# A change to a kernel

A Trainium2 kernel in Tile. Each change is traced through the code before it is run; then its result is given, and at the end why.

## The inputs

From the reference program:

~~~python
kernel_name = 'mk_xattn_ffn_d2_seqx_r8_87b434'
~~~

The reference program's inputs, by name, type and shape:

~~~text
x: float32 [32, 64, 512]
ctx_4096: float32 [32, 64, 512]
L0_xattn_Wq: float32 [512, 4096]
L0_xattn_bq: float32 [4096]
L0_xattn_Wkv: float32 [512, 2048]
L0_xattn_bkv: float32 [2048]
L0_xattn_Wo: float32 [4096, 512]
L0_xattn_bo: float32 [512]
L0_ffn_gate_w: float32 [512, 8]
L0_ffn_up_w: float32 [512, 1024]
L0_ffn_down_w: float32 [1024, 512]
L0_ffn_fc1_w: float32 [512, 256]
L0_ffn_fc2_w: float32 [256, 512]
L0_ffn_expert_w: float32 [256, 256]
L0_ffn_ln_gamma: float32 [512]
L0_ffn_ln_beta: float32 [512]
L1_xattn_wq: float32 [512, 512]
L1_xattn_wk: float32 [128, 512]
L1_xattn_wv: float32 [128, 512]
L1_xattn_wo: float32 [512, 512]
L1_xattn_ln_w: float32 [512]
L1_ffn_W_gate: float32 [512, 8]
L1_ffn_b_gate: float32 [8]
L1_ffn_W_e: float32 [8, 512, 512]
L1_ffn_b_e: float32 [8, 512]
~~~

## The kernel

This version passes the check below. Parts that the changes do not touch are left out, as marked.

~~~python
import math
from contextlib import ExitStack
import concourse.bass as bass
import concourse.tile as tile
from concourse import mybir
from concourse.masks import make_identity
from concourse._compat import with_exitstack
F32 = mybir.dt.float32
I32 = mybir.dt.int32
AF = mybir.ActivationFunctionType
ALU = mybir.AluOpType
AX = mybir.AxisListType
PSUM = bass.MemoryType.PSUM
P = 128
T = 2048
HID = 512
KT = HID // P
CH = 512
NC = T // CH
TT = CH // P
NG = 8
NE = 8
EPS = 1e-5
@with_exitstack
def layers(ctx: ExitStack, tc: tile.TileContext, a: dict, out: bass.AP):
    nc = tc.nc
    nc.scalar.preload_act_table_set("natural_log_exp_and_others")
    const = ctx.enter_context(tc.tile_pool(name="const", bufs=1))
    xpool = ctx.enter_context(tc.tile_pool(name="xres", bufs=1))
    work = ctx.enter_context(tc.tile_pool(name="work", bufs=2))
    small = ctx.enter_context(tc.tile_pool(name="small", bufs=4))
    banks = ExitStack()
    pools = {"psum": banks.enter_context(tc.tile_pool(name="psum", bufs=2, space=PSUM))}
    dram = ctx.enter_context(tc.tile_pool(name="dram", bufs=1, space=bass.MemoryType.DRAM))
    arena = xpool.tile([P, NE, KT, HID], F32, tag="arena", name="arena")
    cells = arena.rearrange("p e k n -> p (e k n)")
    def quarters(at, n):
        return cells[:, at : at + n * 512].rearrange("p (i k n) -> p i k n", k=2, n=256)
    rows_q = [quarters(0, 7), quarters(3584, 7)]
    ctx_q = [
        cells[:, at : at + KT * CH].rearrange("p (k n) -> p k n", k=KT) for at in (7168, 9216)
    ]
    wq_sums, wo_sums, o_sums = (quarters(at, 3) for at in (11264, 12800, 14336))
    up_sums = [quarters(at, 3) for at in (7168, 8704)]
    down_sums = [quarters(at, 3) for at in (0, 1536)]
    row_sums, hid_sums = quarters(3072, 4), [quarters(at, 3) for at in (11264, 12800)]
    gamma, beta = cells[:, 10240:10752], cells[:, 10752:11264]
    ctxT = [
        cells[:, at : at + KT * CH].rearrange("p (k n) -> p k n", k=KT)
        for at in (14336, 5120, 7168, 11264)
    ]
    mix_slots = [cells[:, 10240 + 512 * i : 10752 + 512 * i] for i in range(4)]
    route_rows, route_T = arena[:, 7], arena[:, 6]
    def t8(name):
        return work.tile([P, 4, 512], F32, tag="t8", name=name, bufs=4)
    def t4(name):
        return work.tile([P, 2, 512], F32, tag="t4", name=name, bufs=3)
    def t2(name):
        return work.tile([P, 512], F32, tag="t2", name=name, bufs=7)
    def ps_mm(name):
        return pools["psum"].tile(
            [P, 512], F32, tag="mm", name=name, bufs=pools.get("mm", 4)
        )
    def ps_sc(name):
        return pools["psum"].tile([P, 512], F32, tag="sc", name=name, bufs=2)
    def ps_sc2(name):
        return pools["psum"].tile([P, 2, 512], F32, tag="sc2", name=name, bufs=2)
    def ps_tr(name):
        return pools["psum"].tile([P, 512], F32, tag="tr", name=name, bufs=2)
    def accumulate(ps, pairs):
        for i, (lhsT, rhs) in enumerate(pairs):
            nc.tensor.matmul(ps, lhsT, rhs, start=(i == 0), stop=(i == len(pairs) - 1))
    def pin(ins):
        return tc.keep_in_program_order(ins)
    def accumulate_next(ps, pairs):
        for i, (lhsT, rhs) in enumerate(pairs):
            pin(
                nc.tensor.matmul(ps, lhsT, rhs, start=(i == 0), stop=(i == len(pairs) - 1))
            )
    weights = xpool.tile([P, 2, 5120], F32, tag="weights", name="weights")
    def rows(ap):
        return ap.rearrange("(k p) n -> p k n", p=P)
    def part(w, at, k, n):
        return w[:, at : at + k * n].rearrange("p (k n) -> p k n", k=k)
    def load_attn0(g, slot):
        w = weights[:, slot]
        wq, wk = part(w, 0, KT, 512), part(w, 2048, KT, P)
        wv, wo = part(w, 2560, KT, P), part(w, 3072, 4, HID)
        nc.sync.dma_start(wk, rows(a["Wkv"][:, g * P : (g + 1) * P]))
        nc.sync.dma_start(wq, rows(a["Wq"][:, g * 512 : (g + 1) * 512]))
        nc.sync.dma_start(wv, rows(a["Wkv"][:, (NG + g) * P : (NG + g + 1) * P]))
        nc.sync.dma_start(wo, rows(a["Wo"][g * 512 : (g + 1) * 512, :]))
        return wq, wk, wv, wo
    def load_up():
        w = weights[:, 0]
        up, latent = part(w, 0, KT, 1024), part(w, 4096, KT, 256)
        nc.sync.dma_start(up, rows(a["up_w"]))
        return up, latent
# ... lines 99 to 118 left out
    def load_down():
        w = weights[:, 1]
        down, fc2 = part(w, 0, 8, HID), part(w, 4096, 2, HID)
        nc.sync.dma_start(down, rows(a["down_w"]))
        nc.sync.dma_start(fc2, rows(a["fc2_w"]))
        return down, fc2
    def load_attn1():
        w = weights.rearrange("p i n -> p (i n)")
        kT = [w[:, i : i + CH] for i in (0, 512, 1024, 5632)]
        vb = [part(w, i, 8, P) for i in (1536, 2560, 3584, 4608)]
        wq, wo = part(w, 6144, KT, HID), part(w, 8192, 4, HID)
        wkv = t4("w_kv")
        wk, wv = (wkv[:, i, :].rearrange("p (k n) -> p k n", k=KT) for i in range(2))
        nc.sync.dma_start(wk, rows(a["wk1"]))
        nc.sync.dma_start(wv, rows(a["wv1"]))
        nc.sync.dma_start(wq, rows(a["wq1"]))
        nc.sync.dma_start(wo, rows(a["wo1"]))
        return wq, wk, wv, wo, kT, vb
    def load_experts(es):
        for e in es:
            nc.sync.dma_start(arena[:, e], rows(a["W_e"][e]))
    X = xpool.tile([P, NC * TT, HID], F32, tag="x", name="x")
    xs = [X[:, i, :] for i in range(NC * TT)]
    def load_ctx(c, dst):
        nc.sync.dma_start(dst, rows(a["ctxT"][:, c * CH : (c + 1) * CH]))
# ... lines 144 to 150 left out
    def constant(name, shape, src):
        t = const.tile(shape, F32, tag=name, name=name)
        nc.gpsimd.dma_start(t, src)
        return t
    def gate_columns(name, src):
        t = const.tile([P, KT, 32], F32, tag=name, name=name)
        nc.gpsimd.memset(t, 0.0)
        nc.gpsimd.dma_start(t[:, :, 0:NE], rows(src))
        return t
    ident = const.tile([P, P], F32, tag="ident", name="ident")
# ... lines 161 to 168 left out
    head_mask = const.tile([P, NG], F32, tag="head_mask", name="head_mask")
# ... lines 170 to 172 left out
        base=0, pattern=[[-16, NG]], channel_multiplier=1,
# ... lines 174 to 176 left out
        base=15, pattern=[[16, NG]], channel_multiplier=-1,
    )
    odd_mask = const.tile([P, 2], F32, tag="odd_mask", name="odd_mask")
# ... lines 180 to 182 left out
    pair_mask = const.tile([P, 32], F32, tag="pair_mask", name="pair_mask")
# ... lines 184 to 186 left out
    earlier = const.tile([P, NE, NE], F32, tag="earlier", name="earlier")
# ... lines 188 to 190 left out
        base=0, pattern=[[1, NE], [-1, NE]], channel_multiplier=0,
    )
    before = const.tile([P, P], F32, tag="before", name="before")
    nc.gpsimd.memset(before, 1.0)
    nc.gpsimd.affine_select(
        out=before, in_=before, compare_op=ALU.is_gt, fill=0.0,
        base=0, pattern=[[1, P]], channel_multiplier=-1,
    )
    ones = const.tile([P, P], F32, tag="ones", name="ones")
    nc.gpsimd.memset(ones, 1.0)
    steps = const.tile([P, 64], F32, tag="steps", name="steps")
    nc.gpsimd.iota(
        steps, pattern=[[1, 64]], base=0, channel_multiplier=0,
        allow_small_or_imprecise_dtypes=True,
    )
    GROUPS = [range(0, NC - 1), range(NC - 1, NC)]
    CAP = [len(cs) * CH for cs in GROUPS]
    NB = [2 * cap // P + NE - 1 for cap in CAP]
    xg = [dram.tile([NE * cap, HID], F32, name=f"xg{i}") for i, cap in enumerate(CAP)]
    yg = [dram.tile([nb * P, HID], F32, name=f"yg{i}") for i, nb in enumerate(NB)]
    start_row = const.tile([P, 2, NE], F32, tag="start_row", name="start_row")
    for i, cap in enumerate(CAP):
        nc.gpsimd.iota(
            start_row[:, i, :], pattern=[[cap, NE]], base=0, channel_multiplier=0,
            allow_small_or_imprecise_dtypes=True,
        )
    zero = const.tile([P, P], F32, tag="zero", name="zero")
    nc.gpsimd.memset(zero, 0.0)
    clearings = ([], [])
    waits = mybir.DependencyInfo(mybir.DependencyClass.Sync, mybir.DependencyReason.DATA)
    def clear_lists(e):
        for i, cap in enumerate(CAP):
            ins = nc.sync.dma_start(
                xg[i][e * cap : (e + 1) * cap, :].rearrange("(p m) (k n) -> p (m k) n", p=P, n=P),
                zero[:, None, :].broadcast_to([P, cap // P * KT, P]),
            )
            clearings[i].append(ins.ins)
    def gate_parts(gate, features, ps, name):
        for k in range(KT):
            rhs = features(k)
            rows32 = ps[32 * k : 32 * k + 32, :]
            if len(rhs.shape) == 3:
                rows32 = rows32.rearrange("p (i n) -> p i n", i=rhs.shape[1])
            pin(
                nc.tensor.matmul(
                    rows32, gate[:, k, :], rhs, start=True, stop=True, tile_position=(0, 32 * k)
                )
            )
        parts = t2(f"gp_{name}")
        nc.scalar.copy(parts, ps)
        return parts
    def gate_sums(parts, ps, name):
        for t in range(TT):
            s = slice(t * P, (t + 1) * P)
            pin(nc.tensor.transpose(ps[:, s], parts[:, s], ident))
        logits = small.tile([P, TT, NE], F32, tag="lg", name=f"lgs_{name}")
        pin(
            nc.vector.tensor_reduce(
                logits, ps.rearrange("p (t k e) -> p t e k", t=TT, k=KT)[:, :, 0:NE, :],
                AX.X, ALU.add,
            )
        )
        return logits
    def inv_sqrt(v, name):
        y = small.tile(v.shape, F32, tag="rsqrt", name=f"rs_{name}")
# ... lines 256 to 258 left out
        half = small.tile(v.shape, F32, tag="half", name=f"hf_{name}")
        nc.vector.tensor_scalar(half, v, -0.5, None, ALU.mult)
        u = small.tile(v.shape, F32, tag="newton", name=f"nw_{name}")
        for _ in range(3):
# ... lines 263 to 266 left out
    def row_stats(tiles, name, rms=False):
        mv = small.tile([P, len(tiles), 2], F32, tag="mv", name=f"mv_{name}")
        for t, x in enumerate(tiles):
            st = small.tile([P, 6], F32, tag="bnst", name=f"st_{name}_{t}")
            nc.vector.bn_stats(st, x)
            nc.vector.bn_aggr(mv[:, t, :], st)
        v = small.tile([P, len(tiles)], F32, tag="var", name=f"v_{name}")
        if rms:
            nc.vector.tensor_scalar(
                v, mv[:, :, 1], 1.0 + EPS, EPS * EPS, ALU.mult, ALU.add
            )
        else:
            nc.vector.tensor_scalar(v, mv[:, :, 1], EPS, None, ALU.add)
        return mv, inv_sqrt(v, name)
    def softmax(dst, ps, scale, name):
        d3 = dst.rearrange("p (g m) -> p g m", g=8)
        p3 = ps.rearrange("p (g m) -> p g m", g=8)
        mx = small.tile([P, 8], F32, tag="mx", name=f"mx_{name}")
        nc.vector.tensor_reduce(mx, p3, AX.X, ALU.max)
        nc.vector.tensor_tensor(d3, p3, mx[:, :, None].broadcast_to([P, 8, 64]), ALU.subtract)
        nc.scalar.activation(dst, dst, AF.Exp, scale=scale)
        sm = small.tile([P, 8], F32, tag="sm", name=f"sm_{name}")
        nc.vector.tensor_reduce(sm, d3, AX.X, ALU.add)
        rs = small.tile([P, 8], F32, tag="rs", name=f"rs_{name}")
        nc.vector.reciprocal(rs, sm)
        nc.vector.tensor_tensor(d3, d3, rs[:, :, None].broadcast_to([P, 8, 64]), ALU.mult)
    def chunk_stats(c, name, rms=False):
        return row_stats(xs[c * TT : (c + 1) * TT], name, rms)
    def q_heads(qT, h):
        v = qT.rearrange("p a (b n) -> p (a b) n", n=P)
        return v[:, (h // 2) * 8 : (h // 2) * 8 + 8, (h % 2) * 64 : (h % 2) * 64 + 64]
    def q_pair(qT, p, b):
        return qT.rearrange("p a (b n) -> p (a b) n", n=P)[:, p * 8 + b, :]
    def add_to_x(i, ps):
        nc.vector.tensor_tensor(xs[i], ps, xs[i], ALU.add)
    def left_sums(engine, a11, a12, a21, a22, sums):
        s1, s2, s4 = (sums[:, i] for i in range(3))
        engine.tensor_tensor(s1, a21, a22, ALU.add)
        engine.tensor_tensor(s2, s1, a11, ALU.subtract)
        engine.tensor_tensor(a21, a11, a21, ALU.subtract)
        engine.tensor_tensor(s4, a12, s2, ALU.subtract)
        return {"11": a11, "12": a12, "22": a22, "1": s1, "2": s2, "3": a21, "4": s4}
    def right_sums(engine, b11, b12, b21, b22, sums, t3=None):
        t1, t2, t4 = (sums[:, i] for i in range(3))
        t3 = b12 if t3 is None else t3
        engine.tensor_tensor(t1, b12, b11, ALU.subtract)
        engine.tensor_tensor(t2, b22, t1, ALU.subtract)
        engine.tensor_tensor(t3, b22, b12, ALU.subtract)
        engine.tensor_tensor(t4, b21, t2, ALU.subtract)
        return {"11": b11, "21": b21, "22": b22, "1": t1, "2": t2, "3": t3, "4": t4}
    def quarter(ps, pairs, first=True):
        ps = ps.rearrange("p (m n) -> p m n", m=2)
        for m in range(2):
# ... lines 320 to 329 left out
    def w_quarters(w):
        return [w[:, 2 * i : 2 * i + 2, j * 256 : (j + 1) * 256] for i in range(2) for j in range(2)]
# ... lines 332 to 353 left out
    def attn0_keys(g, c, w):
        n = f"a{g}_{c}"
        pk = ps_mm(f"pk_{n}")
        ct = ctx_q[c % 2]
        accumulate_next(pk, [(w[1][:, k, :], ct[:, k, :]) for k in range(KT)])
        kT = t2(f"kT_{n}")
        nc.scalar.activation(kT, pk, AF.Identity, bias=bkv[:, g : g + 1])
        return kT
    def attn0_values(g, c, w):
        n = f"a{g}_{c}"
        pv = ps_mm(f"pv_{n}")
        ct = ctx_q[c % 2]
        for t in range(TT):
            s = slice(t * P, (t + 1) * P)
            accumulate_next(pv[:, s], [(ct[:, k, s], w[2][:, k, :]) for k in range(KT)])
        v = t2(f"v_{n}")
        nc.vector.tensor_copy(v, pv)
        return v
# ... lines 372 to 377 left out
        def with_bias(ps, heads, name):
            u = t2(f"{name}_{n}")
            for m in range(2):
                nc.scalar.activation(
                    u[:, m * 256 : (m + 1) * 256], ps[:, m * 256 : (m + 1) * 256], AF.Identity,
                    bias=bq[:, 4 * g + 2 * heads + m : 4 * g + 2 * heads + m + 1],
                )
            return u
        def close(heads, half, ps, u):
            nc.vector.tensor_tensor(
                q5[:, heads, :, 4 * half : 4 * half + 4, :],
                ps.rearrange("p (m b q) -> p m b q", m=2, q=64),
                u.rearrange("p (m b q) -> p m b q", m=2, q=64),
                ALU.add,
            )
# ... lines 393 to 417 left out
    def attn0_scores(g, c, kT, qT):
        n = f"a{g}_{c}"
        at = t4(f"at_{n}")
        for p in range(2):
            sc = ps_sc(f"sc_{n}_{p}")
            for b in range(8):
                s = slice(b * 64, (b + 1) * 64)
                accumulate_next(sc[:, s], [(q_pair(qT, p, b), kT[:, s])])
            softmax(at[:, p, :], sc, 1.0 / math.sqrt(128), f"{n}_{p}")
        return at
    def attn0_turn(g, c, at):
        n = f"o{g}_{c}"
        atT = work.tile([P, TT, 2, P], F32, tag="t4", name=f"atT_{n}", bufs=3)
        for p in range(2):
            pt = ps_mm(f"pt_{n}_{p}").rearrange("p (t n) -> p t n", t=TT)
            for t in range(TT):
                pin(
                    nc.tensor.transpose(pt[:, t, :], at[:, p, t * P : (t + 1) * P], ident)
                )
            nc.scalar.copy(atT[:, :, p, :], pt)
        return atT
# ... lines 439 to 459 left out
        def add(tokens, half, ps):
            i = c * TT + 2 * tokens
            dst = X[:, i : i + 2, half * 256 : (half + 1) * 256]
            nc.vector.tensor_tensor(dst, ps.rearrange("p (m n) -> p m n", m=2), dst, ALU.add)
# ... lines 464 to 489 left out
    def open_visit(v):
        w = w_next
        k11, k12, k21, k22 = w_quarters(w[0])
        visits[v] = {"w": w, "q": left_sums(nc.gpsimd, k11, k21, k12, k22, wq_sums)}
# ... lines 494 to 499 left out
    for i in range(len(order) + 1):
# ... lines 501 to 513 left out
        for _ in range(3):
            next(q, None)
        for _ in range(2):
# ... lines 517 to 524 left out
        for _ in range(3):
# ... lines 526 to 528 left out
        if i % 2 == 0:
            if i > 0:
                visit["o"] = right_sums(nc.gpsimd, *w_quarters(visit["w"][3]), wo_sums)
            if i // 2 + 1 < len(visits):
                w_next = load_attn0(order[i + 2][1], (i // 2 + 1) % 2)
        else:
            if i // 2 + 1 < len(visits):
                open_visit(i // 2 + 1)
            else:
                nc.sync.dma_start(gamma, a["gamma"].broadcast_to([P, HID]))
                nc.sync.dma_start(beta, a["beta"].broadcast_to([P, HID]))
                up, latent = load_up()
                ups = []
                for j in range(2):
                    k11, k12, k21, k22 = w_quarters(up[:, :, j * 512 : (j + 1) * 512])
                    ups.append(left_sums(nc.gpsimd, k11, k21, k12, k22, up_sums[j]))
            if i % 4 == 1:
                clear_lists(i // 4)
        if i + 1 < len(order):
            cn, gn = order[i + 1]
            if cn not in rights:
                rights[cn] = attn0_in(cn)
            w = visits[(i + 1) // 2]["w"]
            kT, v = attn0_keys(gn, cn, w), attn0_values(gn, cn, w)
            if gn == NG - 1 and cn + 2 < NC:
                load_ctx(cn + 2, ctx_q[cn % 2])
    down, fc2 = load_down()
# ... lines 556 to 588 left out
    def ffn_route(c, parts):
        n = f"f{c}"
        logits = gate_sums(parts, ps_sc(f"lg_{n}"), n)
        top = small.tile([P, TT, NE], F32, tag="top", name=f"top_{n}")
        for t in range(TT):
            nc.vector.max(top[:, t, :], logits[:, t, :])
        rw = small.tile([P, TT], F32, tag="rw", name=f"rw_{n}")
        nc.vector.tensor_tensor(rw, top[:, :, 0], top[:, :, 1], ALU.add)
        return rw
# ... lines 598 to 610 left out
    def ffn_up(c, right):
        hs = [t8(f"hs_f{c}_{j}").rearrange("p i (k n) -> p i k n", k=2) for j in range(2)]
        def half(j):
            n, left = f"f{c}_{j}", ups[j]
            def keep(ps, name):
                u = t2(f"{name}_{n}")
                nc.scalar.copy(u, ps)
                return u
            def close(block, ps, u):
                h = hs[j][:, block].rearrange("p k n -> p (k n)")
                nc.vector.tensor_tensor(h, ps, u, ALU.add)
                nc.scalar.activation(h, h, AF.Relu)
                nc.gpsimd.tensor_tensor(h, h, h, ALU.mult)
# ... lines 624 to 649 left out
        for _ in range(7):
# ... lines 651 to 663 left out
        def both(left, right):
            return [(lefts[j][left], downs[j][right]) for j in range(2)]
        def add(tokens, half, ps):
            dst = s8[:, 2 * tokens : 2 * tokens + 2, half * 256 : (half + 1) * 256]
            nc.vector.tensor_tensor(dst, ps.rearrange("p (m n) -> p m n", m=2), dst, ALU.add)
# ... lines 669 to 715 left out
    pools["psum"] = banks.enter_context(tc.tile_pool(name="psum1", bufs=2, space=PSUM))
    pools["mm"] = 2
    key_slots = bo
    def attn1_keys(c):
        n = f"k{c}"
        pk = ps_mm(f"pk_{n}")
        accumulate_next(pk, [(wk1[:, k, :], ctxT[c][:, k, :]) for k in range(KT)])
        nc.scalar.copy(kT1[c], pk)
        pv = ps_mm(f"pv_{n}")
        for t in range(TT):
            s = slice(t * P, (t + 1) * P)
            accumulate_next(pv[:, s], [(ctxT[c][:, k, s], wv1[:, k, :]) for k in range(KT)])
        v, swapped = t2(f"v_{n}"), t2(f"vs_{n}")
        nc.scalar.copy(v, pv)
        nc.sync.dma_start(swapped[0:64, :], v[64:128, :])
        nc.sync.dma_start(swapped[64:128, :], v[0:64, :])
        return v, swapped
    def attn1_blocks(c, v, swapped):
        for r in range(2):
            half = slice(64 * r, 64 * r + 64)
            for i in range(2):
# ... lines 737 to 744 left out
                )
    def norm_row(c, t, stats, h, i=None):
        mv, rstd = stats
        i = t if i is None else i
        pin(
            nc.vector.tensor_scalar(
                h, xs[c * TT + t], mv[:, i, 0:1], rstd[:, i : i + 1], ALU.subtract, ALU.mult
            )
        )
    def turn_row(t, h, res, name):
        pt = ps_tr(f"pt_{name}_{t}").rearrange("p (k n) -> p k n", k=KT)
        for k in range(KT):
            pin(
                nc.tensor.transpose(pt[:, k, :], h[:, k * P : (k + 1) * P], ident)
            )
        nc.scalar.copy(res[:, :, t * P : (t + 1) * P], pt)
    def attn1_mask(c, b):
        i = (c * 8 + b) % 4
        kb = key_slots[:, i * P : (i + 1) * P]
        pin(
            nc.gpsimd.tensor_tensor(
                kb.rearrange("p (r m) -> p r m", r=2),
                kT1[c][:, None, b * 64 : (b + 1) * 64].broadcast_to([P, 2, 64]),
                odd_mask[:, :, None].broadcast_to([P, 2, 64]),
                ALU.mult,
            )
        )
        return kb
    def attn1_scores(c, b, qT, kb):
        n = f"b{c}_{b}"
        at = t4(f"at_{n}").rearrange("p u (i n) -> p (u i) n", i=2)
# ... lines 776 to 782 left out
        for u in range(2):
            s4 = sc[u][:, :, 0:256].rearrange("p i (g m) -> p i g m", m=64)
            a4 = at[:, 2 * u : 2 * u + 2, :].rearrange("p i (g m) -> p i g m", m=64)
            mx = small.tile([P, 2, 4], F32, tag="mx", name=f"mx_{n}_{u}")
# ... lines 787 to 807 left out
    def attn1_mix(c, b, atT, oT):
# ... lines 809 to 828 left out
        pin(
            nc.gpsimd.tensor_tensor(
                oT[:, :, (b % 2) * 64 : (b % 2) * 64 + 64],
                z.rearrange("p (j q) -> p j q", j=4), t.rearrange("p (j q) -> p j q", j=4),
                ALU.mult,
            )
        )
    def attn1_out(k, oT, halves):
        for i in halves:
            pp = ps_mm(f"pp_{k}_{i}")[:, 0:256]
            ss = slice(256 * i, 256 * i + 256)
            accumulate_next(pp, [(oT[:, j, :], wo1[:, j, ss]) for j in range(4)])
            x = xs[k][:, ss]
            nc.vector.tensor_tensor(x, pp, x, ALU.add)
    def attn1_queries(c, rT, qT, j, halves):
        for i in halves:
            pq = ps_mm(f"pq_b{c}_{j}_{i}")[:, 0:256]
            ss = slice(256 * i, 256 * i + 256)
            accumulate_next(
                pq, [(wq1[:, k, j * P : (j + 1) * P], rT[:, k, ss]) for k in range(KT)]
            )
            nc.scalar.copy(
                q_heads(qT, j)[:, 4 * i : 4 * i + 4], pq.rearrange("p (b q) -> p b q", q=64)
            )
    counts, slots = {}, {}
    def route_parts(c, fT):
        n = f"e{c}"
        return gate_parts(gate1, lambda k: fT[:, k, :], ps_tr(f"gp_{n}"), n)
    def route_keep(c, parts):
        n = f"e{c}"
        logits = gate_sums(parts, ps_tr(f"lg_{n}"), n)
        pin(
            nc.vector.tensor_tensor(
                logits, logits, b_gate[:, None, :].broadcast_to([P, TT, NE]), ALU.add
            )
        )
        rank = small.tile([P, TT, NE], F32, tag="rank", name=f"rank_{n}", bufs=2)
        shape = [P, TT, NE, NE]
        other = logits[:, :, None, :].broadcast_to(shape)
        own = logits[:, :, :, None].broadcast_to(shape)
        tmp = t2(f"cmp_{n}").rearrange("p (i t e f) -> p i t e f", i=2, t=TT, e=NE)
# ... lines 870 to 879 left out
        keep = small.tile([P, TT, NE], F32, tag="keep", name=f"keep_{n}")
        pin(nc.vector.tensor_scalar(keep, rank, 1.5, None, ALU.is_lt))
        return keep
    def route_places(c, keep):
# ... lines 884 to 889 left out
        tot = small.tile([P, 2, TT, NE], F32, tag="tot", name=f"tot_{n}", bufs=2)
        pin(nc.vector.tensor_copy(tot, cnt[:, 0:64].rearrange("p (i t e) -> p i t e", i=2, t=TT)))
        run = small.tile([P, TT + 1, NE], F32, tag="run", name=f"run_{n}", bufs=2)
        if i in counts:
            pin(nc.vector.tensor_copy(run[:, 0, :], counts[i]))
        else:
            pin(nc.vector.memset(run[:, 0, :], 0.0))
        for t in range(TT):
            pin(nc.vector.tensor_tensor(run[:, t + 1, :], run[:, t, :], tot[:, 1, t, :], ALU.add))
        counts[i] = run[:, TT, :]
        pos = small.tile([P, TT, NE], F32, tag="pos", name=f"pos_{n}")
        pin(nc.vector.tensor_tensor(pos, tot[:, 0], run[:, 0:TT, :], ALU.add))
        slots[c] = (pos, keep)
        return chosen(pos, keep, start_row[:, i, :], n)
    scatters = ([], [])
    def route_row(c, h, at, t, r):
        i = 0 if c in GROUPS[0] else 1
        ins = pin(
            nc.gpsimd.indirect_dma_start(
                out=xg[i],
                out_offset=bass.IndirectOffsetOnAxis(ap=at[:, r, t : t + 1], axis=0),
                in_=h[:, t, :],
                in_offset=None,
            )
        )
        for other in scatters[i]:
            tc.declare_no_dep(ins.ins, other, reason="rows of a list are distinct")
        for clearing in clearings[i]:
            tc.add_manual_dep(ins.ins, clearing.name, waits, reason="cleared before")
        scatters[i].append(ins.ins)
    def chosen(pos, keep, offset, name):
        q = small.tile([P, TT, NE], F32, tag="q", name=f"q_{name}", bufs=2)
        pin(nc.vector.tensor_tensor(q, pos, offset[:, None, :].broadcast_to([P, TT, NE]), ALU.add))
        pin(nc.vector.tensor_tensor(q, q, keep, ALU.mult))
        two = small.tile([P, 2, TT], F32, tag="two", name=f"two_{name}", bufs=2)
        pin(nc.vector.tensor_reduce(two[:, 1, :], q, AX.X, ALU.max))
        pin(nc.vector.tensor_reduce(two[:, 0, :], q, AX.X, ALU.add))
        pin(nc.vector.tensor_tensor(two[:, 0, :], two[:, 0, :], two[:, 1, :], ALU.subtract))
        at = small.tile([P, 2, TT], I32, tag=f"at_{name}", name=f"at_{name}", bufs=1)
        pin(nc.vector.tensor_copy(at, two))
        return at
    def close_lists(i):
        n = f"l{i}"
        top = CAP[i] // P
        lst = small.tile([P, 3, NE], F32, tag="lst", name=f"lst_{n}", bufs=2)
        cmp = small.tile([P, NE, 12], F32, tag="cmp", name=f"cmp_{n}", bufs=1)
        pin(nc.vector.tensor_scalar(lst[:, 2, :], counts[i], 1.0 / P, None, ALU.mult))
        pin(
            nc.vector.tensor_tensor(
                cmp[:, :, 0:top],
                lst[:, 2, :, None].broadcast_to([P, NE, top]),
                steps[:, None, 0:top].broadcast_to([P, NE, top]),
                ALU.is_gt,
            )
        )
        pin(nc.vector.tensor_reduce(lst[:, 0, :], cmp[:, :, 0:top], AX.X, ALU.add))
        pin(
            nc.vector.tensor_tensor(
                cmp[:, :, 0:NE], lst[:, 0, None, :].broadcast_to([P, NE, NE]), earlier, ALU.mult
            )
        )
        pin(nc.vector.tensor_reduce(lst[:, 1, :], cmp[:, :, 0:NE], AX.X, ALU.add))
        pin(nc.vector.tensor_tensor(lst[:, 2, :], lst[:, 0, :], lst[:, 1, :], ALU.add))
        nb = NB[i]
        own = small.tile([1, 32, NE], F32, tag="own", name=f"own_{n}", bufs=1)[:, 0:nb, :]
        blk = small.tile([1, 4, 32], F32, tag="blk", name=f"blk_{n}", bufs=1)[:, :, 0:nb]
        pin(
            nc.vector.tensor_tensor(
                own,
                lst[0:1, 2, None, :].broadcast_to([1, nb, NE]),
                steps[0:1, 0:nb, None].broadcast_to([1, nb, NE]),
                ALU.is_le,
            )
        )
        pin(nc.vector.tensor_reduce(blk[:, 0, :], own, AX.X, ALU.add))
        pin(nc.vector.tensor_scalar(blk[:, 0, :], blk[:, 0, :], float(NE - 1), None, ALU.min))
        pin(
            nc.vector.tensor_tensor(
                own, own, lst[0:1, 0, None, :].broadcast_to([1, nb, NE]), ALU.mult
            )
        )
        pin(nc.vector.tensor_reduce(blk[:, 1, :], own, AX.X, ALU.add))
        pin(nc.vector.tensor_tensor(blk[:, 1, :], steps[0:1, 0:nb], blk[:, 1, :], ALU.subtract))
        pin(
            nc.vector.tensor_scalar(
                blk[:, 1, :], blk[:, 1, :], float(top - 1), float(P), ALU.min, ALU.mult
            )
        )
        pin(nc.vector.tensor_scalar(blk[:, 2, :], blk[:, 0, :], float(CAP[i]), None, ALU.mult))
        pin(nc.vector.tensor_tensor(blk[:, 1, :], blk[:, 1, :], blk[:, 2, :], ALU.add))
        bi = small.tile([1, 2, 32], I32, tag="bi", name=f"bi_{n}", bufs=2)[:, :, 0:nb]
        pin(nc.vector.tensor_copy(bi, blk[:, 0:2, :]))
        return bi, lst
    def token_rows(i, lst):
        n = f"l{i}"
        off = small.tile([P, NE], F32, tag="off", name=f"off_{n}", bufs=1)
        pin(nc.vector.tensor_scalar(off, lst[:, 1, :], float(P), None, ALU.mult))
        return [chosen(*slots[c], off, f"{n}_{c}") for c in GROUPS[i]]
    def load_rows(i, j0, bi):
        xr = t8(f"xr_{i}_{j0}")
        for j in range(j0, min(j0 + 4, NB[i])):
            v = nc.values_load(
                bi[0:1, 1, j : j + 1], engines=[mybir.EngineType.SP],
                min_val=0, max_val=NE * CAP[i] - P,
                skip_runtime_bounds_check_because="an expert's list and a block within it",
            )
            load = nc.sync.dma_start(xr[:, j - j0, :], xg[i][bass.ds(v, P), :])
            for ins in scatters[i]:
                tc.add_manual_dep(load.ins, ins.name, waits, reason="all rows are written")
        return xr
    def block_turn(i, j, xr):
        pt = ps_tr(f"px_{i}_{j}").rearrange("p (k n) -> p k n", k=KT)
        for k in range(KT):
            pin(
                nc.tensor.transpose(pt[:, k, :], xr[:, j % 4, k * P : (k + 1) * P], ident)
            )
        xT = t2(f"xT_{i}_{j}").rearrange("p (k n) -> p k n", k=KT)
        nc.scalar.copy(xT, pt)
        return xT
    def block_expert(i, j, xT, bi):
        n = f"{i}_{j}"
        v = [
            nc.values_load(
                bi[0:1, 0, j : j + 1], engines=[e], min_val=0, max_val=NE - 1,
                skip_runtime_bounds_check_because="a count of lists, cut at NE - 1",
            )
            for e in (mybir.EngineType.PE, mybir.EngineType.DVE)
        ]
        py = ps_mm(f"py_{n}")
        flat = arena.rearrange("p e k n -> p (e k) n")
        accumulate_next(
            py, [(xT[:, k, :], flat[:, bass.ds(v[0] * KT + k, 1), :]) for k in range(KT)]
        )
        y = t2(f"y_{n}")
        pin(nc.vector.tensor_tensor(y, py, be1[:, bass.ds(v[1], 1), :], ALU.add))
        nc.scalar.activation(y, y, AF.Relu, scale=0.5)
        nc.scalar.dma_start(yg[i][j * P : (j + 1) * P, :], y)
    def gather(i, u, t, at, ys):
        for r in range(2):
            nc.gpsimd.indirect_dma_start(
                out=ys[:, r, :],
                out_offset=None,
                in_=yg[i],
                in_offset=bass.IndirectOffsetOnAxis(ap=at[u][:, r, t : t + 1], axis=0),
            )
    def combine(c, t, ys):
        x = xs[c * TT + t]
        pin(nc.vector.tensor_tensor(ys[:, 0, :], ys[:, 0, :], ys[:, 1, :], ALU.add))
        pin(nc.vector.tensor_tensor(x, x, ys[:, 0, :], ALU.add))
        nc.sync.dma_start(out[(c * TT + t) * P : (c * TT + t + 1) * P, :], x)
    for k in range(KT):
        nc.scalar.activation(wq1[:, k, :], wq1[:, k, :], AF.Copy, scale=ln_w[:, k : k + 1])
    prep = {}
    def rows_step(c, t0):
        n = f"b{c}"
        if t0 == 0:
            prep["rT", c] = t8(f"rT_{n}")
        prep["hb", c, t0] = [t2(f"h_{n}_{t}") for t in (t0, t0 + 1)]
        for i in range(2):
            norm_row(c, t0 + i, prep["stats", c], prep["hb", c, t0][i])
    def turn_step(c, t0):
        for i in range(2):
            turn_row(t0 + i, prep["hb", c, t0][i], prep["rT", c], f"b{c}")
    def route_step(c, step):
        n = f"e{c}"
        if step in ("rows0", "rows2"):
            t0 = int(step[-1])
            if t0 == 0:
                prep["h"] = route_rows if c < NC - 2 else t8(f"h_{n}")
            stats = row_stats([xs[c * TT + t0 + i] for i in range(2)], f"{n}_{t0}")
            for i in range(2):
                norm_row(c, t0 + i, stats, prep["h"][:, t0 + i, :], i)
        elif step in ("turn0", "turn2"):
            t0 = int(step[-1])
            if t0 == 0:
                prep["fT"] = route_T if c < NC - 2 else t8(f"fT_{n}")
            for t in (t0, t0 + 1):
                turn_row(t, prep["h"][:, t, :], prep["fT"], n)
        elif step == "logits":
            prep["parts"] = route_parts(c, prep["fT"])
        elif step == "ranks":
            prep["keep"] = route_keep(c, prep["parts"])
        elif step == "places":
            at = route_places(c, prep["keep"])
            sends.extend((c, prep["h"], at, t, r) for t in range(TT) for r in range(2))
    sends, lists, kb, ats = [], [], {}, {}
    vs = [attn1_keys(0)]
# ... lines 1077 to 1079 left out
    for b in range(2):
        kb[b] = attn1_mask(0, b)
    vs.append(attn1_keys(1))
    attn1_blocks(0, *vs[0])
    prep["stats", 1] = chunk_stats(1, "b1", rms=True)
    prep["qT", 0] = t8("qT_b0")
    for j in range(4):
        attn1_queries(0, prep["rT", 0], prep["qT", 0], j, (0, 1))
    rows_step(1, 0)
    vs.append(attn1_keys(2))
    attn1_blocks(1, *vs[1])
    turn_step(1, 0)
    rows_step(1, 2)
    vs.append(attn1_keys(3))
    turn_step(1, 2)
    load_experts(range(5))
    be1 = weights[:, 0, 0 : NE * HID].rearrange("p (e n) -> p e n", e=NE)
    ROUTE = {
        0: ["rows0"], 1: ["turn0"], 3: ["rows2"], 4: ["turn2"], 5: ["logits"], 6: ["ranks", "places"]
    }
    ROUTE_LAST = {0: ["rows0"], 1: ["turn0"], 2: ["turn2"], 3: ["logits"], 4: ["ranks", "places"]}
    mixes = {}
    def mix_slot(k):
        if k % 4 == 0 and k // 4 == NC - 1:
            last = t8("mix_last")
            mixes.update({k + i: last[:, i, :] for i in range(4)})
        return mixes.get(k, mix_slots[k % 4]).rearrange("p (j q) -> p j q", j=4)
    oTs = {}
    NI = 8 * NC
    for i in range(NI + 1):
# ... lines 1110 to 1140 left out
        if i > 0:
            if i % 2 == 1:
                oTs[i // 2] = mix_slot(i // 2)
            attn1_mix(*divmod(i - 1, 8), atT, oTs[(i - 1) // 2])
        if i > 2:
            k = (i - 3) // 2
            if c == NC - 1 and b > 0 or c == NC:
                if i % 2 == 1:
                    attn1_out(k, oTs.pop(k), (0, 1))
            else:
                attn1_out(k, oTs[k], (1 - i % 2,))
        if c == NC - 1 and b == 1:
            route_step(c - 1, "rows2")
        if c == NC - 1 and b == 6:
            lists.append([*close_lists(0)])
        for _ in range(2):
            if sends:
                route_row(*sends.pop(0))
        if c == NC - 1 and b == 1:
            load_experts(range(5, NE))
    blocks = [(0, j) for j in range(NB[0])] + [(1, j) for j in range(NB[1])]
    assert not sends
    first, xr, turned, done, waiting = NB[0], {}, None, 0, []
    between = {
        1: ["rows0"], 2: ["rows2"], 4: ["turn0"], 5: ["turn2"], 6: ["logits"], 7: ["ranks"],
        9: ["places"],
    }
    for m in range(len(blocks) + 1):
        xT = turned
        if m < len(blocks):
            i, j = blocks[m]
            if j % 4 == 0:
                xr[i] = load_rows(i, j, lists[i][0])
            turned = block_turn(i, j, xr[i])
            if m == 0:
                attn1_out(NC * TT - 1, oTs.pop(NC * TT - 1), (0, 1))
        if m > 0:
            il, jl = blocks[m - 1]
            block_expert(il, jl, xT, lists[il][0])
        for step in between.get(m, ()):
            route_step(NC - 1, step)
        if sends:
            route_row(*sends.pop(0))
        if m == 13:
            lists.append([*close_lists(1)])
        elif m == 15:
            rows_of = [token_rows(i, lists[i][1]) for i in range(2)]
        if m > first + 2 and done < len(GROUPS[0]) * TT:
            u, t = divmod(done, TT)
            ys = t4(f"ys_{u}_{t}")
            gather(0, u, t, rows_of[0], ys)
            waiting.append((GROUPS[0][u], t, ys))
            done += 1
        while waiting and (len(waiting) > 2 or m == len(blocks)):
            combine(*waiting.pop(0))
    ys = [t8(f"ys_{t}") for t in range(2)]
    for t in range(TT):
        gather(1, 0, t, rows_of[1], ys[t // 2][:, 2 * (t % 2) : 2 * (t % 2) + 2, :])
    for t in range(TT):
        combine(NC - 1, t, ys[t // 2][:, 2 * (t % 2) : 2 * (t % 2) + 2, :])
def kernel(
    x, ctx_4096, L0_xattn_Wq, L0_xattn_bq, L0_xattn_Wkv, L0_xattn_bkv, L0_xattn_Wo,
    L0_xattn_bo, L0_ffn_gate_w, L0_ffn_up_w, L0_ffn_down_w, L0_ffn_fc1_w, L0_ffn_fc2_w,
    L0_ffn_expert_w, L0_ffn_ln_gamma, L0_ffn_ln_beta, L1_xattn_wq, L1_xattn_wk, L1_xattn_wv,
    L1_xattn_wo, L1_xattn_ln_w, L1_ffn_W_gate, L1_ffn_b_gate, L1_ffn_W_e, L1_ffn_b_e,
):
    import numpy as np
    import concourse.bacc as bacc
    from concourse.bass_utils import run_bass_kernel_spmd
    laid = {
        "x": x.reshape(T, HID),
        "ctxT": ctx_4096.reshape(T, HID).T,
        "Wq": L0_xattn_Wq,
        "bqT": L0_xattn_bq.reshape(32, P).T,
        "Wkv": L0_xattn_Wkv,
        "bkvT": L0_xattn_bkv.reshape(16, P).T,
        "Wo": L0_xattn_Wo,
        "bo": L0_xattn_bo.reshape(1, HID),
        "gate_w": L0_ffn_gate_w,
        "up_w": L0_ffn_up_w,
        "down_w": L0_ffn_down_w,
        "fc1_w": L0_ffn_fc1_w,
        "fc2_w": L0_ffn_fc2_w,
        "expert_w": L0_ffn_expert_w,
        "gamma": L0_ffn_ln_gamma.reshape(1, HID),
        "beta": L0_ffn_ln_beta.reshape(1, HID),
        "wq1": L1_xattn_wq.reshape(NG, 4, 16, HID).transpose(3, 1, 0, 2).reshape(HID, HID),
        "wk1": L1_xattn_wk.T,
        "wv1": L1_xattn_wv.T,
        "wo1": L1_xattn_wo.reshape(HID, NG, 4, 16).transpose(2, 1, 3, 0).reshape(HID, HID),
        "ln_wT": L1_xattn_ln_w.reshape(KT, P).T,
        "W_gate": L1_ffn_W_gate,
        "b_gate": L1_ffn_b_gate.reshape(1, NE),
        "W_e": L1_ffn_W_e,
        "b_e": L1_ffn_b_e,
    }
    nc = bacc.Bacc("TRN2", target_bir_lowering=False, num_devices=1)
    arrays, aps = {}, {}
    for name, v in laid.items():
        v = np.ascontiguousarray(v)
        arrays[f"in_{name}"] = v
        aps[name] = nc.dram_tensor(
            f"in_{name}", v.shape, mybir.dt.from_np(v.dtype), kind="ExternalInput"
        ).ap()
    out = nc.dram_tensor("out_0", (T, HID), F32, kind="ExternalOutput").ap()
    with tile.TileContext(nc) as tc:
        layers(tc, aps, out)
    r = run_bass_kernel_spmd(nc, [arrays], core_ids=[0])
    return r.results[0]["out_0"].reshape(x.shape)
~~~

## The check

Each version is built for the chip and then run in the instruction-level simulator with its race detector on. The run must end, and the outputs must be finite and agree with the reference within bounds. A version can fail by a data race, a semaphore race, a deadlock, NaN or inf, wrong values, a read of memory that it has not written, or a refusal by the build. The simulator fills memory that was never written with NaN and refuses most reads of bytes that still belong to an earlier tile. Tile gives a tile its slot at its first write; tiles of one tag take their slots in the order in which the code first writes them, while other ready work may be reordered; a deadlock over slots is found when the kernel is built.

## Change 1, to the kernel above

~~~diff
--- before.py
+++ after.py
@@ -20,6 +20,7 @@
 TT = CH // P
 NG = 8
 NE = 8
+ROW = HID + 4
 EPS = 1e-5
 @with_exitstack
 def layers(ctx: ExitStack, tc: tile.TileContext, a: dict, out: bass.AP):
@@ -49,10 +50,14 @@
         cells[:, at : at + KT * CH].rearrange("p (k n) -> p k n", k=KT)
         for at in (14336, 5120, 7168, 11264)
     ]
-    mix_slots = [cells[:, 10240 + 512 * i : 10752 + 512 * i] for i in range(4)]
-    route_rows, route_T = arena[:, 7], arena[:, 6]
+    mix_slots = [cells[:, 10224 + 512 * i : 10736 + 512 * i] for i in range(4)]
+    route_T = cells[:, 12272:14320].rearrange("p (k n) -> p k n", k=KT)
+    route_rows = cells[:, 14320:16384].rearrange("p (t n) -> p t n", n=ROW)
+    def list_rows(name):
+        return work.tile([P, 4, ROW], F32, tag="t8", name=name, bufs=4)
     def t8(name):
-        return work.tile([P, 4, 512], F32, tag="t8", name=name, bufs=4)
+        t = list_rows(name).rearrange("p i n -> p (i n)")
+        return t[:, 0:2048].rearrange("p (i n) -> p i n", i=4)
     def t4(name):
         return work.tile([P, 2, 512], F32, tag="t4", name=name, bufs=3)
     def t2(name):
@@ -206,23 +211,32 @@
     GROUPS = [range(0, NC - 1), range(NC - 1, NC)]
     CAP = [len(cs) * CH for cs in GROUPS]
     NB = [2 * cap // P + NE - 1 for cap in CAP]
-    xg = [dram.tile([NE * cap, HID], F32, name=f"xg{i}") for i, cap in enumerate(CAP)]
-    yg = [dram.tile([nb * P, HID], F32, name=f"yg{i}") for i, nb in enumerate(NB)]
+    xg = [dram.tile([NE * cap, ROW], F32, name=f"xg{i}") for i, cap in enumerate(CAP)]
     start_row = const.tile([P, 2, NE], F32, tag="start_row", name="start_row")
     for i, cap in enumerate(CAP):
         nc.gpsimd.iota(
             start_row[:, i, :], pattern=[[cap, NE]], base=0, channel_multiplier=0,
             allow_small_or_imprecise_dtypes=True,
         )
-    zero = const.tile([P, P], F32, tag="zero", name="zero")
-    nc.gpsimd.memset(zero, 0.0)
+    QUARTER = ROW // 4
+    empty = const.tile([P, QUARTER], F32, tag="empty", name="empty")
+    def empty_rows(i):
+        nc.gpsimd.memset(empty, 0.0)
+        at = HID - 3 * QUARTER
+        nc.gpsimd.iota(
+            empty[:, at : at + 1].bitcast(I32), pattern=[[0, 1]], base=GROUPS[1 - i][0] * CH,
+            channel_multiplier=1,
+        )
     clearings = ([], [])
     waits = mybir.DependencyInfo(mybir.DependencyClass.Sync, mybir.DependencyReason.DATA)
-    def clear_lists(e):
-        for i, cap in enumerate(CAP):
+    def clear_list(i, e):
+        if e == 0:
+            empty_rows(i)
+        rows_of = xg[i][e * CAP[i] : (e + 1) * CAP[i], :]
+        for m in range(0, CAP[i] // P):
             ins = nc.sync.dma_start(
-                xg[i][e * cap : (e + 1) * cap, :].rearrange("(p m) (k n) -> p (m k) n", p=P, n=P),
-                zero[:, None, :].broadcast_to([P, cap // P * KT, P]),
+                rows_of[m * P : (m + 1) * P, :].rearrange("p (k n) -> p k n", n=QUARTER),
+                empty[:, None, :].broadcast_to([P, 4, QUARTER]),
             )
             clearings[i].append(ins.ins)
     def gate_parts(gate, features, ps, name):
@@ -542,8 +556,10 @@
                 for j in range(2):
                     k11, k12, k21, k22 = w_quarters(up[:, :, j * 512 : (j + 1) * 512])
                     ups.append(left_sums(nc.gpsimd, k11, k21, k12, k22, up_sums[j]))
-            if i % 4 == 1:
-                clear_lists(i // 4)
+            for e in (range(i - 9, i - 7) if 9 <= i < 17 else ()):
+                clear_list(0, e)
+            if 21 <= i < 29:
+                clear_list(1, i - 21)
         if i + 1 < len(order):
             cn, gn = order[i + 1]
             if cn not in rights:
@@ -840,6 +856,8 @@
             accumulate_next(pp, [(oT[:, j, :], wo1[:, j, ss]) for j in range(4)])
             x = xs[k][:, ss]
             nc.vector.tensor_tensor(x, pp, x, ALU.add)
+            if i == 1:
+                nc.sync.dma_start(out[k * P : (k + 1) * P, :], xs[k])
     def attn1_queries(c, rT, qT, j, halves):
         for i in halves:
             pq = ps_mm(f"pq_b{c}_{j}_{i}")[:, 0:256]
@@ -850,7 +868,7 @@
             nc.scalar.copy(
                 q_heads(qT, j)[:, 4 * i : 4 * i + 4], pq.rearrange("p (b q) -> p b q", q=64)
             )
-    counts, slots = {}, {}
+    counts = {}
     def route_parts(c, fT):
         n = f"e{c}"
         return gate_parts(gate1, lambda k: fT[:, k, :], ps_tr(f"gp_{n}"), n)
@@ -899,7 +917,6 @@
         counts[i] = run[:, TT, :]
         pos = small.tile([P, TT, NE], F32, tag="pos", name=f"pos_{n}")
         pin(nc.vector.tensor_tensor(pos, tot[:, 0], run[:, 0:TT, :], ALU.add))
-        slots[c] = (pos, keep)
         return chosen(pos, keep, start_row[:, i, :], n)
     scatters = ([], [])
     def route_row(c, h, at, t, r):
@@ -979,14 +996,9 @@
         pin(nc.vector.tensor_tensor(blk[:, 1, :], blk[:, 1, :], blk[:, 2, :], ALU.add))
         bi = small.tile([1, 2, 32], I32, tag="bi", name=f"bi_{n}", bufs=2)[:, :, 0:nb]
         pin(nc.vector.tensor_copy(bi, blk[:, 0:2, :]))
-        return bi, lst
-    def token_rows(i, lst):
-        n = f"l{i}"
-        off = small.tile([P, NE], F32, tag="off", name=f"off_{n}", bufs=1)
-        pin(nc.vector.tensor_scalar(off, lst[:, 1, :], float(P), None, ALU.mult))
-        return [chosen(*slots[c], off, f"{n}_{c}") for c in GROUPS[i]]
+        return bi
     def load_rows(i, j0, bi):
-        xr = t8(f"xr_{i}_{j0}")
+        xr = list_rows(f"xr_{i}_{j0}")
         for j in range(j0, min(j0 + 4, NB[i])):
             v = nc.values_load(
                 bi[0:1, 1, j : j + 1], engines=[mybir.EngineType.SP],
@@ -1006,7 +1018,7 @@
         xT = t2(f"xT_{i}_{j}").rearrange("p (k n) -> p k n", k=KT)
         nc.scalar.copy(xT, pt)
         return xT
-    def block_expert(i, j, xT, bi):
+    def block_expert(i, j, xT, bi, xr):
         n = f"{i}_{j}"
         v = [
             nc.values_load(
@@ -1022,21 +1034,18 @@
         )
         y = t2(f"y_{n}")
         pin(nc.vector.tensor_tensor(y, py, be1[:, bass.ds(v[1], 1), :], ALU.add))
-        nc.scalar.activation(y, y, AF.Relu, scale=0.5)
-        nc.scalar.dma_start(yg[i][j * P : (j + 1) * P, :], y)
-    def gather(i, u, t, at, ys):
-        for r in range(2):
+        nc.scalar.activation(y, y, AF.Relu, scale=xr[:, j % 4, HID + 1 : HID + 2])
+        pin(
             nc.gpsimd.indirect_dma_start(
-                out=ys[:, r, :],
-                out_offset=None,
-                in_=yg[i],
-                in_offset=bass.IndirectOffsetOnAxis(ap=at[u][:, r, t : t + 1], axis=0),
-            )
-    def combine(c, t, ys):
-        x = xs[c * TT + t]
-        pin(nc.vector.tensor_tensor(ys[:, 0, :], ys[:, 0, :], ys[:, 1, :], ALU.add))
-        pin(nc.vector.tensor_tensor(x, x, ys[:, 0, :], ALU.add))
-        nc.sync.dma_start(out[(c * TT + t) * P : (c * TT + t + 1) * P, :], x)
+                out=out,
+                out_offset=bass.IndirectOffsetOnAxis(
+                    ap=xr[:, j % 4, HID : HID + 1].bitcast(I32), axis=0
+                ),
+                in_=y,
+                in_offset=None,
+                compute_op=ALU.add,
+            )
+        )
     for k in range(KT):
         nc.scalar.activation(wq1[:, k, :], wq1[:, k, :], AF.Copy, scale=ln_w[:, k : k + 1])
     prep = {}
@@ -1055,10 +1064,15 @@
         if step in ("rows0", "rows2"):
             t0 = int(step[-1])
             if t0 == 0:
-                prep["h"] = route_rows if c < NC - 2 else t8(f"h_{n}")
+                prep["h"] = route_rows if c < NC - 2 else list_rows(f"h_{n}")
+                nc.gpsimd.iota(
+                    prep["h"][:, :, HID : HID + 1].bitcast(I32), pattern=[[P, TT], [0, 1]],
+                    base=c * CH, channel_multiplier=1,
+                )
+                nc.gpsimd.memset(prep["h"][:, :, HID + 1 :], 0.5)
             stats = row_stats([xs[c * TT + t0 + i] for i in range(2)], f"{n}_{t0}")
             for i in range(2):
-                norm_row(c, t0 + i, stats, prep["h"][:, t0 + i, :], i)
+                norm_row(c, t0 + i, stats, prep["h"][:, t0 + i, 0:HID], i)
         elif step in ("turn0", "turn2"):
             t0 = int(step[-1])
             if t0 == 0:
@@ -1092,7 +1106,7 @@
     rows_step(1, 2)
     vs.append(attn1_keys(3))
     turn_step(1, 2)
-    load_experts(range(5))
+    load_experts(range(4))
     be1 = weights[:, 0, 0 : NE * HID].rearrange("p (e n) -> p e n", e=NE)
     ROUTE = {
         0: ["rows0"], 1: ["turn0"], 3: ["rows2"], 4: ["turn2"], 5: ["logits"], 6: ["ranks", "places"]
@@ -1152,15 +1166,15 @@
         if c == NC - 1 and b == 1:
             route_step(c - 1, "rows2")
         if c == NC - 1 and b == 6:
-            lists.append([*close_lists(0)])
+            lists.append(close_lists(0))
         for _ in range(2):
             if sends:
                 route_row(*sends.pop(0))
         if c == NC - 1 and b == 1:
-            load_experts(range(5, NE))
+            load_experts(range(4, NE))
     blocks = [(0, j) for j in range(NB[0])] + [(1, j) for j in range(NB[1])]
     assert not sends
-    first, xr, turned, done, waiting = NB[0], {}, None, 0, []
+    xr, turned = {}, None
     between = {
         1: ["rows0"], 2: ["rows2"], 4: ["turn0"], 5: ["turn2"], 6: ["logits"], 7: ["ranks"],
         9: ["places"],
@@ -1170,34 +1184,19 @@
         if m < len(blocks):
             i, j = blocks[m]
             if j % 4 == 0:
-                xr[i] = load_rows(i, j, lists[i][0])
-            turned = block_turn(i, j, xr[i])
+                xr[i, j // 4] = load_rows(i, j, lists[i])
+            turned = block_turn(i, j, xr[i, j // 4])
             if m == 0:
                 attn1_out(NC * TT - 1, oTs.pop(NC * TT - 1), (0, 1))
         if m > 0:
             il, jl = blocks[m - 1]
-            block_expert(il, jl, xT, lists[il][0])
+            block_expert(il, jl, xT, lists[il], xr[il, jl // 4])
         for step in between.get(m, ()):
             route_step(NC - 1, step)
         if sends:
             route_row(*sends.pop(0))
         if m == 13:
-            lists.append([*close_lists(1)])
-        elif m == 15:
-            rows_of = [token_rows(i, lists[i][1]) for i in range(2)]
-        if m > first + 2 and done < len(GROUPS[0]) * TT:
-            u, t = divmod(done, TT)
-            ys = t4(f"ys_{u}_{t}")
-            gather(0, u, t, rows_of[0], ys)
-            waiting.append((GROUPS[0][u], t, ys))
-            done += 1
-        while waiting and (len(waiting) > 2 or m == len(blocks)):
-            combine(*waiting.pop(0))
-    ys = [t8(f"ys_{t}") for t in range(2)]
-    for t in range(TT):
-        gather(1, 0, t, rows_of[1], ys[t // 2][:, 2 * (t % 2) : 2 * (t % 2) + 2, :])
-    for t in range(TT):
-        combine(NC - 1, t, ys[t // 2][:, 2 * (t % 2) : 2 * (t % 2) + 2, :])
+            lists.append(close_lists(1))
 def kernel(
     x, ctx_4096, L0_xattn_Wq, L0_xattn_bq, L0_xattn_Wkv, L0_xattn_bkv, L0_xattn_Wo,
     L0_xattn_bo, L0_ffn_gate_w, L0_ffn_up_w, L0_ffn_down_w, L0_ffn_fc1_w, L0_ffn_fc2_w,
~~~

### Trace

1. The diff in order, without judgement.
   - `ROW = HID + 4` = 516.
   - Arena views: `mix_slots` move to 10224, `route_T` to 12272:14320, `route_rows` to 14320:16384. Tag t8 becomes `[P, 4, ROW]`, with `t8` a view of its first 2048 columns.
   - `xg` rows widen to 516, and `yg` goes.
   - `zero` becomes `empty` `[P, 129]` with an int32 column. `clear_lists` becomes `clear_list(i, e)`, called from new loop positions.
   - `attn1_out` writes `xs[k]` to `out` after half 1.
   - `slots`, `token_rows`, `gather` and `combine` go, and `close_lists` returns only `bi`.
   - `block_expert` scales by a column of `xr` and accumulates into `out` by an indirect DMA.
   - `route_step` writes token numbers and 0.5 into the tail of `h`.
   - Experts load as 0..3, then 4..7.

2. Arena arithmetic. `arena` holds 8 * 4 * 512 = 16384 columns. `mix_slots` span 10224..12272, `route_T` 12272..14320, and `route_rows` 14320 + 4 * 516 = 16384, so it ends exactly. Expert 4 is 8192..10240, which overlaps `mix_slots` by 16 columns. Could its load destroy a mix slot? It now loads at c = 3, b = 1 (i = 25), after `attn1_out` at that i, where k = (25 - 3) // 2 = 11. Slots k = 12..15 come from `mix_last`. `load_experts(range(4))` stops at column 8192. Closed.

3. Space. Tag t8 grows by 64 bytes per slot, 256 bytes over four; `empty` adds 4 bytes before padding. `off` and the `at_l…` tiles go. The growth is small.

4. Slots of t8 in the last loop. Tile `xr(0,0)` is first written at m = 0, `h_e3` at m = 1, `xr(0,1)` and `fT_e3` at m = 4, `xr(0,2)` at m = 8. The fifth can take the slot of `xr(0,0)`, whose last reader is now the scatter in `block_expert(0, 3)` at m = 4, earlier in program order and dependent on no later tile. At m = 12, `xr(0,3)` needs any free slot of the tag, with `h_e3` perhaps still holding its own. The sends of `h_e3` run from m = 9, one per trip, so they end at m = 16. Does `xr(0,3)` wait on a send issued after it? The send waits on its own indices and clearings, and the scatter queue has no need of `xr(0,3)` unless a pinned accumulate stands ahead of the send. `xr(0,1)` is free after `block_expert(0, 7)` at m = 8, so a free slot exists. No cycle is shown.

5. The write to `out`. Halves for k = 0: i = 3 gives half 0, i = 4 gives half 1, so `if i == 1` fires with both halves added. From i = 25 both halves come together; k = 15 runs at m = 0. The first accumulate is at m = 1. `out` has ordinary dependency tracking and no `declare_no_dep` on these accumulates, so the read-modify-writes of successive DMAs are ordered. The skill page on DMA warns that nothing holds the bytes of an accumulate and that repeated indices in one DMA lose additions. A block holds one expert's tokens, each once, plus empty rows of the other group numbered base + p, so the indices are distinct. Closed.

6. The layout of an empty row. `QUARTER` = 129, `at` = 512 - 387 = 125. Four copies put the number at 125, 254, 383 and 387 + 125 = 512 = `HID`. Column 513 is 0, so the scale is 0 and relu gives 0. The numbers in 125, 254 and 383 are tiny floats, finite. The iota for `h` gives c * 512 + 128 t + p. Both gpsimd writes target SBUF, and the later rewrite of `empty` for list 1 waits on list 0's clears as an ordinary write after read.

7. Removed protection: unused blocks. `NB[0]` = 24 + 7 = 31 and `NB[1]` = 8 + 7 = 15 are upper bounds. For j at or above the total, every `own` is 1, `blk[:, 0, :]` is 8, cut to 7, and `blk[:, 1, :]` is j - total: 0, 1, 2. Those trips therefore load expert 7's block 0, 1, 2 again. Formerly their rows of `yg` were never gathered. Now they go through `compute_op=ALU.add`, with 0.5 in column 513 for real tokens. Is the total always 31? That needs gaps of 31 * 128 - 3072 = 896 rows over eight lists, 112 each on average, which is unlikely. So expert 7's contribution is added twice for some tokens. This is a finding of wrong values, seen only when the output is compared.

8. Which clears run. The replaced lines stand at twelve columns, inside the `else:` of `if i % 2 == 0`, so i is odd. The old `if i % 4 == 1: clear_lists(i // 4)` gave i = 1, 5, ..., 29 and e = 0..7.
   - List 0: `range(i - 9, i - 7) if 9 <= i < 17`. i = 9 gives 0, 1; 11 gives 2, 3; 13 gives 4, 5; 15 gives 6, 7. All eight, with 12 DMAs each.
   - List 1: `if 21 <= i < 29: clear_list(1, i - 21)`. i = 21 gives 0, 23 gives 2, 25 gives 4, 27 gives 6. Lists 1, 3, 5 and 7 get no clear.
   Is there another writer of those rows? Only `route_row`, which writes as many rows as tokens chose the expert. No other call to `clear_list` appears in the diff.

9. Who reads them. `load_rows(1, j0, bi)` loads full blocks: `xg[1][bass.ds(v, P), :]`, 128 rows from e * 512 + 128 b. Group 1 spreads 512 * 2 = 1024 choices over eight lists, about 128 each. Unless the counts of lists 1, 3, 5 and 7 are all multiples of 128, the last block of such a list contains rows never written. These are DRAM rows that the simulator filled with NaN.

10. What follows. If the load itself is not refused, the rows land in `xr`. `block_turn` transposes them, the expert's matmul takes them, and column 513 is a NaN scale. Column 512 is reinterpreted as int32: the bits of a NaN are a number beyond 2 billion, or negative, used as a row of `out`, which has 2048 rows. So the index is out of bounds as well. In the passing code every list was cleared, so no unwritten row was loaded.

11. The remaining places. The manual waits from clearings to scatters iterate `clearings[1]`, which holds 4 * 4 = 16 entries rather than 32; nothing else depends on its length. The activation's `scale` is a `[P, 1]` fp32 operand in SBUF, legal for ScalarE; the accumulating DMA is issued from gpsimd, the only issuer the skill page on DMA allows for it. In `attn1_mix`, `attn1_scores` and `route_places` some lines are left out, and nothing is rested on them.

12. Weighing. Step 7 gives finite errors, found only at the end. Steps 8 to 10 stop the run or poison it earlier: at list 1's blocks, from m = 31 on, rows that were never written are read and then used as scatter indices out of range. NaN on the way is the neighbouring description, but the root is the unwritten read and the out-of-range index. The forecast is a failure by a read of memory never written.

Verdict before the run: it reads memory that it has not written, or goes out of bounds (chance of passing: 3 in 100).

### Result

The version produced NaN or inf.

~~~text
NonfiniteError: xg1_140 has 10836 nan elements, 16.40625%
~~~

## Trying a fix

Steps 8 to 10 found it: 10836 / 516 = 21 rows, and 21/128 = 16.40625%, one loaded block of `xg[1]`, likely from an uncleared odd list. Step 7's repeated blocks and `rows0`'s iota, which renumbers row tails likely still unsent in `route_rows`, need mending too.

~~~diff
--- before.py
+++ after.py
@@ -212,5 +212,5 @@
     CAP = [len(cs) * CH for cs in GROUPS]
     NB = [2 * cap // P + NE - 1 for cap in CAP]
-    xg = [dram.tile([NE * cap, ROW], F32, name=f"xg{i}") for i, cap in enumerate(CAP)]
+    xg = [dram.tile([NE * cap + P, ROW], F32, name=f"xg{i}") for i, cap in enumerate(CAP)]
     start_row = const.tile([P, 2, NE], F32, tag="start_row", name="start_row")
     for i, cap in enumerate(CAP):
@@ -233,6 +233,7 @@
         if e == 0:
             empty_rows(i)
-        rows_of = xg[i][e * CAP[i] : (e + 1) * CAP[i], :]
-        for m in range(0, CAP[i] // P):
+        top = CAP[i] // P + (1 if e == NE - 1 else 0)
+        rows_of = xg[i][e * CAP[i] : e * CAP[i] + top * P, :]
+        for m in range(0, top):
             ins = nc.sync.dma_start(
                 rows_of[m * P : (m + 1) * P, :].rearrange("p (k n) -> p k n", n=QUARTER),
@@ -559,6 +560,6 @@
             for e in (range(i - 9, i - 7) if 9 <= i < 17 else ()):
                 clear_list(0, e)
-            if 21 <= i < 29:
-                clear_list(1, i - 21)
+            for e in (range(i - 21, i - 19) if 21 <= i < 29 else ()):
+                clear_list(1, e)
         if i + 1 < len(order):
             cn, gn = order[i + 1]
@@ -980,5 +981,4 @@
         )
         pin(nc.vector.tensor_reduce(blk[:, 0, :], own, AX.X, ALU.add))
-        pin(nc.vector.tensor_scalar(blk[:, 0, :], blk[:, 0, :], float(NE - 1), None, ALU.min))
         pin(
             nc.vector.tensor_tensor(
@@ -995,4 +995,6 @@
         pin(nc.vector.tensor_scalar(blk[:, 2, :], blk[:, 0, :], float(CAP[i]), None, ALU.mult))
         pin(nc.vector.tensor_tensor(blk[:, 1, :], blk[:, 1, :], blk[:, 2, :], ALU.add))
+        pin(nc.vector.tensor_scalar(blk[:, 1, :], blk[:, 1, :], float(NE * CAP[i]), None, ALU.min))
+        pin(nc.vector.tensor_scalar(blk[:, 0, :], blk[:, 0, :], float(NE - 1), None, ALU.min))
         bi = small.tile([1, 2, 32], I32, tag="bi", name=f"bi_{n}", bufs=2)[:, :, 0:nb]
         pin(nc.vector.tensor_copy(bi, blk[:, 0:2, :]))
@@ -1003,5 +1005,5 @@
             v = nc.values_load(
                 bi[0:1, 1, j : j + 1], engines=[mybir.EngineType.SP],
-                min_val=0, max_val=NE * CAP[i] - P,
+                min_val=0, max_val=NE * CAP[i],
                 skip_runtime_bounds_check_because="an expert's list and a block within it",
             )
@@ -1066,9 +1068,9 @@
             if t0 == 0:
                 prep["h"] = route_rows if c < NC - 2 else list_rows(f"h_{n}")
-                nc.gpsimd.iota(
-                    prep["h"][:, :, HID : HID + 1].bitcast(I32), pattern=[[P, TT], [0, 1]],
-                    base=c * CH, channel_multiplier=1,
-                )
-                nc.gpsimd.memset(prep["h"][:, :, HID + 1 :], 0.5)
+            nc.gpsimd.iota(
+                prep["h"][:, t0 : t0 + 2, HID : HID + 1].bitcast(I32), pattern=[[P, 2], [0, 1]],
+                base=c * CH + t0 * P, channel_multiplier=1,
+            )
+            nc.gpsimd.memset(prep["h"][:, t0 : t0 + 2, HID + 1 :], 0.5)
             stats = row_stats([xs[c * TT + t0 + i] for i in range(2)], f"{n}_{t0}")
             for i in range(2):
~~~

At i = 21, 23, 25, 27 two lists each are cleared: 32 blocks for list 1. Trips past the total read one spare cleared block at row NE * CAP[i], whose scale 0 adds nothing. Each pair of rows gets its own numbers, after the earlier sends of that pair. The spare block costs DRAM and one more clearing DMA for each `xg`. The remaining risk is the ordering of accumulates into `out`, which no run has yet reached; a pass is likely. Chance of passing: 80 in 100.

The patched version passed the check.

The run confirms the patch as a whole; it was not run on a chip. All lists are cleared, so the fault is cured. The renumbering mend, which rests partly on left-out lines, and the spare block had no run of their own. "32 blocks for list 1" should be 33 with the spare. "no run has yet reached" is false: reused t8 slots make earlier accumulates precede list 1's loads.

## Why change 1 failed

The rule comes from the check's description: memory never written is NaN. Before the change, `i % 4 == 1` with `clear_lists(i // 4)` gave e = 0 to 7 for both lists, so each block that `load_rows` fetched had been cleared.

A second rule covers step 7: a repeated block is harmless while its result is not gathered, but adds twice into `out`.

On a chip (not run) the rows would hold leftover bytes, and columns 512 and 513 serve as row number and scale of an accumulate into `out`, so results would likely be corrupted.

The trace in hindsight. Step 8 decided it by seeing that only odd i reach the call; steps 9 and 10 follow it to the loaded block.

Step 12 is right about the unwritten read, but its forecast of the kind, "a failure by a read of memory never written", is false: the checker reported the NaN that this read met in `xg1`. Its "used as scatter indices out of range", the verdict's "or goes out of bounds" and step 10's consequences are not shown by the message.

Step 7's second fault, expert 7's blocks repeated for j beyond the total, is sound from the code, but no run tested it alone; the patched version sends those trips to a spare cleared block. Step 5's "plus empty rows of the other group" does not hold for lists 1, 3, 5 and 7 of `xg[1]`, as step 8 shows.

Step 6 checks the values of the iota for `h` but not its timing: at `rows0` it writes the tails of all four rows of `route_rows`, likely before the previous chunk's last sends. That rests on left-out lines. That i runs to 29 rests on `order`, whose definition is left out; that only odd i reach the call does not.

To carry over. When the schedule of calls that initialise memory is rewritten inside a branch that runs only on some trips, list the trips that really reach it and check that every row loaded later is written before its load.
